# A change to a kernel

A Trainium2 kernel in raw Bass for eight cores. Each change is traced through the code before it is run; then its result is given, and at the end why.

## The inputs

From the reference program:

~~~python
kernel_name = 'mk_conv_seq_d1_conv_nchw512_aa349c'
_drawn_inputs = setup_inputs
def setup_inputs(seed: int = 0):
    np.random.seed(seed)
    _w = jnp.asarray
    def _rec_inputs():
        import jax
        import jax.numpy as jnp
        _gk = jax.random.key(seed)
        x = -0.000125 + 0.9999 * jax.random.normal(jax.random.fold_in(_gk, 1), (4, 512, 128, 128), jnp.float32)
        return x
    x = _rec_inputs()
    def _L0_conv_setup():
        import jax, jax.numpy as jnp
        import numpy as np
        DIM = 512
        NB = 8
        BS = DIM // NB
        MODES = (64, 33)
        LAM = 0.01
        B, H, W = (4, 128, 128)
        def _complex_linear(zr, zi, wr, wi, br, bi):
            yr = jnp.einsum('bhwni,nij->bhwnj', zr, wr) - jnp.einsum('bhwni,nij->bhwnj', zi, wi) + br
            yi = jnp.einsum('bhwni,nij->bhwnj', zr, wi) + jnp.einsum('bhwni,nij->bhwnj', zi, wr) + bi
            return (yr, yi)
        def _softshrink(y, lam):
            return jnp.sign(y) * jnp.maximum(jnp.abs(y) - lam, 0.0)
        key = jax.random.key(seed)
        ks = jax.random.split(key, 10)
        f32 = jnp.float32
        return {'x': jax.random.normal(ks[0], (B, DIM, H, W), dtype=f32), 'w1_real': jax.random.normal(ks[1], (NB, BS, BS), dtype=f32) * 0.02, 'w1_imag': jax.random.normal(ks[2], (NB, BS, BS), dtype=f32) * 0.02, 'b1_real': jax.random.normal(ks[3], (NB, BS), dtype=f32) * 0.02, 'b1_imag': jax.random.normal(ks[4], (NB, BS), dtype=f32) * 0.02, 'w2_real': jax.random.normal(ks[5], (NB, BS, BS), dtype=f32) * 0.02, 'w2_imag': jax.random.normal(ks[6], (NB, BS, BS), dtype=f32) * 0.02, 'b2_real': jax.random.normal(ks[7], (NB, BS), dtype=f32) * 0.02, 'b2_imag': jax.random.normal(ks[8], (NB, BS), dtype=f32) * 0.02, 'fuse_w': jax.random.normal(ks[9], (DIM, DIM), dtype=f32) * 0.02}
    _L0_conv_all = _L0_conv_setup()
    _L0_conv_in = {k: v for k, v in _L0_conv_all.items() if k in ('w1_real', 'w1_imag', 'b1_real', 'b1_imag', 'w2_real', 'w2_imag', 'b2_real', 'b2_imag', 'fuse_w', )}
    del _L0_conv_all
    return {
        "x": x,
        "L0_conv_w1_real": _L0_conv_in["w1_real"],
        "L0_conv_w1_imag": _L0_conv_in["w1_imag"],
        "L0_conv_b1_real": _L0_conv_in["b1_real"],
        "L0_conv_b1_imag": _L0_conv_in["b1_imag"],
        "L0_conv_w2_real": _L0_conv_in["w2_real"],
        "L0_conv_w2_imag": _L0_conv_in["w2_imag"],
        "L0_conv_b2_real": _L0_conv_in["b2_real"],
        "L0_conv_b2_imag": _L0_conv_in["b2_imag"],
        "L0_conv_fuse_w": _L0_conv_in["fuse_w"],
    }
def setup_inputs(seed=0):
    import zlib
    import numpy as np
    out = dict(_drawn_inputs(seed))
    spreads = {}
    factors = {'L0_conv_w1_real': 8.0,
     'L0_conv_w1_imag': 8.0,
     'L0_conv_b1_real': 8.0,
     'L0_conv_b1_imag': 8.0,
     'L0_conv_w2_real': 8.0,
     'L0_conv_w2_imag': 8.0,
     'L0_conv_b2_real': 8.0,
     'L0_conv_b2_imag': 8.0}
    for name, (base, spread) in spreads.items():
        noise = np.random.default_rng([zlib.crc32(name.encode()), seed]).standard_normal(out[name].shape)
        drawn = base * np.exp(spread * noise) if base else spread * noise
        out[name] = jnp.asarray(drawn.astype(out[name].dtype))
    for name, factor in factors.items():
        out[name] = (out[name] * factor).astype(out[name].dtype)
    return out
~~~

## The kernel

This version passes the check below.

~~~python
from contextlib import ExitStack
import concourse.bass as bass
from concourse import mybir
B, C, H, W = 4, 512, 128, 128
NB, BS = 8, 64
KH, KW = 64, 33
LAM = 0.01
P = 128
CORES = 8
CB = C // P
HO = H * B // CORES
R2 = 2 * KW
SN = R2
NCONST = R2 + 5 * P
FIRST = CB - 1
XC = 16
XB = 4
X_CHUNKS = P // XC
S1_C = 8
S1_JOBS = P // S1_C
S2_JOBS = (KW + 7) // 8
LN = 352
L_JOBS = KH * KW // LN
T_JOBS = 5
KN = KW - 1
I1_KW = 4
I1_JOBS = KN // (2 * I1_KW)
EB = 4
MLP_ORDER = (("s2", 0), ("s2", 1), ("l1", 0), ("s2", 2), ("l1", 1), ("l2", 0), ("s2", 3),
             ("l1", 2), ("s2", 4), ("l2", 1), ("l1", 3), ("l2", 2), ("l1", 4), ("l2", 3), ("l1", 5),
             ("t", 0), ("t", 1), ("l2", 4), ("l2", 5))
I2_BEFORE = (("l1", 2), ("l2", 2), ("l2", 3))
ETB = 3
TH = 4
TP = TH * W
TILES = HO // TH
AHEAD = [(0, k) for k in range(FIRST)] + [(1, 0), (1, 1), (0, CB - 1), (1, 2)]
PIECES = AHEAD + [(m, k) for m in range(TILES) for k in range(CB) if (m, k) not in AHEAD]
TURN = {piece: n for n, piece in enumerate(PIECES)}
def forward_jobs():
    last = CB - 1
    jobs = [("s1", j, 0) for j in range(S1_JOBS)]
    def last_rows_back(cb):
        return [("i1", 3, cb), ("i0", 0, cb)]
    for cb in range(CB):
        next_s1 = iter([("s1", j, cb + 1) for j in range(S1_JOBS)] if cb < last else [])
        def some_s1(n=1):
            return [job for _, job in zip(range(n), next_s1)]
        for stage, j in MLP_ORDER:
            if cb == last and (stage, j) in I2_BEFORE:
                jobs.append(("i2", I2_BEFORE.index((stage, j)), cb))
            if (stage, j) == ("s2", 0) or stage in ("l1", "l2"):
                jobs += some_s1()
            jobs.append((stage, j, cb))
            if cb == last and (stage, j) == ("s2", 0):
                jobs += last_rows_back(cb - 1)
        if cb < last:
            jobs += [("i1", 0, cb)] + some_s1() + [("i1", 1, cb), ("t", 2, cb), ("t", 3, cb), ("t", 4, cb)]
            jobs += some_s1(S1_JOBS) + [("i1", 2, cb)] + (last_rows_back(cb) if cb < last - 1 else [])
        else:
            jobs += [("i1", 0, cb), ("i1", 1, cb), ("t", 2, cb), ("t", 3, cb), ("t", 4, cb), ("i1", 2, cb)] + last_rows_back(cb)
            jobs += [("mix", 0, cb)] + [("i2", j, cb) for j in range(FIRST, len(AHEAD))] + [("mix", 1, cb)]
    return jobs
def slots():
    free, slot_of, before, user = [0, 1, 2, 3], [], [], {}
    for n, (stage, _, _) in enumerate(JOBS):
        slot = free.pop(0)
        if stage != "mix":
            free.append(slot)
        slot_of.append(slot)
        before.append(user.get(slot))
        user[slot] = n
    return slot_of, before, free
JOBS = forward_jobs()
SLOT, BEFORE, I2_SLOTS = slots()
DONE = {job: n + 1 for n, job in enumerate(JOBS)}
def spectral_mix(nc, xw, xp, mlp, bias, fuse_t, const, out, spill):
    fp32 = mybir.dt.float32
    fp32r = mybir.dt.float32r
    ALU = mybir.AluOpType
    ACT = mybir.ActivationFunctionType
    spill_store = spill.rearrange("k h (r m) c -> k (h r) m c", r=2)
    spill_load = spill.rearrange("k h m c -> k m h c")
    with ExitStack() as ctx:
        def sb(name, shape, dt=fp32):
            return ctx.enter_context(nc.sbuf_tensor(name, shape, dt))
        def sem(name):
            return ctx.enter_context(nc.semaphore(name))
        cst = sb("cst", [P, NCONST])
        f_w = cst[:, 0:SN]
        f_hr, f_hi, g_h, g_w, ident = [cst[:, R2 + P * n:R2 + P * (n + 1)] for n in range(5)]
        g_parts = sb("g_parts", [P, 2, W], fp32r)
        fuse_raw = sb("fuse_raw", [P, CB, C])
        fuse_hi = sb("fuse_hi", [P, CB, C], fp32r)
        fuse_lo = sb("fuse_lo", [P, CB, C], fp32r)
        mlp_w = sb("mlp_w", [P, 2, 4, P])
        mlp_b = sb("mlp_b", [P, 4])
        shrink_b = sb("shrink_b", [P, 2, 2])
        zero = sb("zero", [P, 4, BS])
        xbuf = sb("xbuf", [P, XB, XC * H])
        xc = xbuf[:, :, :].rearrange("p n (c h) -> p n c h", h=H)
        xt = xbuf[:, :, :].rearrange("p n (k q) -> p n k q", k=CB)
        modes = sb("modes", [P, 2, KW * KH])
        modes_k = modes[:, :, :].rearrange("p g (m k) -> p g m k", k=KH)
        shrunk = sb("shrunk", [P, 2, 2, 2, LN])
        with nc.sbuf_tensor("V", [P, KW, P], fp32) as V:
            pass
        sb("V_first", [P, KW * P - 4 * LN])
        hid = sb("hid", [P, 2, 2, LN])
        E_hi = sb("E_hi", [P, EB, 2 * I1_KW, P], fp32r)
        E_lo = sb("E_lo", [P, EB, 2 * I1_KW, P], fp32r)
        e0 = sb("e0", [P, CB, HO])
        with nc.sbuf_tensor("Bw", [P, 2, R2, P], fp32) as Bw:
            pass
        et, u_hi, u_lo = [], [], []
        for m in range(2):
            et.append(sb(f"et{m}", [P, TH, C], fp32r))
        u_hi.append(sb("u_hi0", [P, CB, TP], fp32r))
        u_lo.append(sb("u_lo0", [P, CB, TP], fp32r))
        sb("Bw_rest0", [P, P * R2 - 2 * (TH * C + CB * TP)])
        et.append(sb("et2", [P, TH, C], fp32r))
        u_hi.append(sb("u_hi1", [P, CB, TP], fp32r))
        u_lo.append(sb("u_lo1", [P, CB, TP], fp32r))
        ot_even = sb("ot_even", [P, CB, TP])
        sb("Bw_rest1", [P, P * R2 - TH * C - 3 * CB * TP])
        modes_flat = modes[:, :, :].rearrange("p g n -> p (g n)")
        u_odd, ot_odd = [modes_flat[:, n * CB * TP:(n + 1) * CB * TP].rearrange("p (k q) -> p k q", q=TP) for n in range(2)]
        u = [fuse_raw[:, :, :], u_odd]
        ot = [ot_even[:, :, :], ot_odd]
        ps = ctx.enter_context(nc.psum_tensor("ps", [P, 8, 512], fp32))
        def bank(n, half):
            return ps[:, 2 * SLOT[n] + half, :]
        def s1_out(n, half):
            return bank(n, half)[:, 0:4 * SN].rearrange("p (c m) -> p m c", m=SN)[:, 0:R2, :]
        def slot(n, p0):
            return ps[p0:p0 + 64, 2 * SLOT[n]:2 * SLOT[n] + 2, :].rearrange("p a n -> p (a n)")
        def i2_out(m, k):
            turn = TURN[m, k]
            slot = SLOT[JOBS.index(("i2", turn, CB - 1))] if turn < len(AHEAD) else I2_SLOTS[(turn - len(AHEAD)) % 2]
            return ps[:, 2 * slot:2 * slot + 2, :].rearrange("p a n -> p (a n)").rearrange("p (h g w) -> p h g w", g=2, w=W)
        def mix_out(o):
            return bank(JOBS.index(("mix", o // 2, CB - 1)), o % 2)
        f_w_in, const_in, g_hi_ready, g_ready = sem("f_w_in"), sem("const_in"), sem("g_hi_ready"), sem("g_ready")
        fuse_in, fuse_hi_ready, fuse_lo_ready = sem("fuse_in"), sem("fuse_hi_ready"), sem("fuse_lo_ready")
        zeroed, w_in, b_in, wneg_ready = sem("zeroed"), sem("w_in"), sem("b_in"), sem("wneg_ready")
        negb_ready, shrink_b_ready = sem("negb_ready"), sem("shrink_b_ready")
        x_first_in = sem("x_first_in")
        x_in = [sem(f"x_in{n}") for n in range(XB)]
        job_done = sem("job_done")
        PER = {"b_act": S1_JOBS, "b_dve": S1_JOBS, "z_act": S2_JOBS, "z_dve": S2_JOBS, "h_act": L_JOBS, "y_act": L_JOBS,
               "v_act": T_JOBS - 1, "v_dve": T_JOBS, "e0_act": 1, "e_act": I1_JOBS, "e_dve": I1_JOBS, "u_ready": 0}
        evac = {n: sem(n) for n in PER}
        pos_ready, d_ready = sem("pos_ready"), sem("d_ready")
        SPILLS = 2 * 16
        spilled = [sem(f"spilled{n}") for n in range(EB)]
        head_spilled = sem("head_spilled")
        et_in = [sem(f"et_in{n}") for n in range(ETB)]
        et_early_in = [sem(f"et_early_in{n}") for n in range(ETB)]
        et_third_in = [sem(f"et_third_in{n}") for n in range(2)]
        i2_done, mix_done = sem("i2_done"), sem("mix_done")
        ux_ready, u_ready, uhi_ready, ulo_ready = sem("ux_ready"), evac["u_ready"], sem("uhi_ready"), sem("ulo_ready")
        out_ready = sem("out_ready")
        stored = [sem(f"stored{n}") for n in range(2)]
        block = ctx.enter_context(nc.Block())
        def spilled_modes(eng, s):
            eng.wait_ge(spilled[s % EB], (s // EB + 1) * SPILLS)
        def spilled_blocks(eng, blocks):
            for s in range(blocks * I1_JOBS - EB, blocks * I1_JOBS):
                spilled_modes(eng, s)
        def et_loads(m):
            return 1 + m // ETB * CB
        def tile_in(eng, m):
            eng.wait_ge(x_in[m % XB], (CB * X_CHUNKS // XB + m // XB + 1) * 16)
        @block.sync
        def _(sp):
            sp.dma_start(cst[:, 0:SN], const[:, 0:SN]).then_inc(f_w_in, 16)
            for half in range(2):
                part = slice(half * S1_C * H, (half + 1) * S1_C * H)
                sp.dma_start(xbuf[:, 0, part], xw[0, :, part]).then_inc(x_in[0] if half else x_first_in, 16)
            def spill_modes(cb, j, rows, done):
                s = cb * I1_JOBS + j
                for part, (E, ready) in enumerate(((E_hi, "e_act"), (E_lo, "e_dve"))):
                    sp.wait_ge(evac[ready], s + 1)
                    m, p0, p1 = part * KN + 2 * I1_KW * j, 2 * rows.start, 2 * rows.stop
                    sp.dma_start(spill_store[cb, p0:p1, m:m + 2 * I1_KW, :].rearrange("p m c -> p (m c)"),
                                 E[p0:p1, s % EB, :, :].bitcast(fp32).rearrange("p m c -> p (m c)")).then_inc(done, 16)
            def load_modes(m, k, done):
                sp.dma_start(et[m % ETB][:, :, k * P:(k + 1) * P].bitcast(fp32), spill_load[k, :, m * TH:(m + 1) * TH, :]).then_inc(done, 16)
            def load_chunk(q):
                sp.dma_start(xbuf[:, q % XB, :], xw[q, :, :]).then_inc(x_in[q % XB], 16)
            def load_tile(m):
                sp.dma_start(xbuf[:, m % XB, :], xp[m, :, :]).then_inc(x_in[m % XB], 16)
            load_chunk(1)
            sp.dma_start(cst[:, SN:NCONST], const[:, SN:NCONST]).then_inc(const_in, 16)
            for q in range(2, XB):
                load_chunk(q)
            for stage, j, cb in JOBS:
                if stage == "s1" and (j + 1) * S1_C % XC == 0:
                    q = cb * X_CHUNKS + (j + 1) * S1_C // XC - 1 + XB
                    sp.wait_ge(job_done, DONE[stage, j, cb])
                    if q < CB * X_CHUNKS:
                        load_chunk(q)
                    else:
                        load_tile(q - CB * X_CHUNKS)
                    if q == 2 * X_CHUNKS:
                        sp.dma_start(fuse_raw[:, :, :], fuse_t.rearrange("(k c) o -> c k o", c=P)).then_inc(fuse_in, 16)
                elif stage == "i1" and cb < FIRST:
                    spill_modes(cb, j, range(HO), spilled[j % EB])
                elif (stage, j, cb) == ("s2", S2_JOBS - 1, CB - 2):
                    sp.wait_ge(job_done, DONE[stage, j, cb])
                    spilled_blocks(sp, FIRST - 1)
                    for m in range(2):
                        for k in range(FIRST - 1):
                            load_modes(m, k, et_early_in[m])
                elif (stage, j, cb) == ("s2", 1, CB - 1):
                    spilled_blocks(sp, FIRST)
                    for m in range(2):
                        load_modes(m, FIRST - 1, et_third_in[m])
                elif (stage, j, cb) == ("s2", S2_JOBS - 1, CB - 1):
                    sp.wait_ge(job_done, DONE[stage, j, cb])
                    for k in range(FIRST):
                        load_modes(2, k, et_early_in[2])
            head, tail = range(2 * TH), range(2 * TH, HO)
            for j in range(I1_JOBS - 2):
                spill_modes(CB - 1, j, range(HO), spilled[j % EB])
            for j in range(I1_JOBS - 2, I1_JOBS):
                spill_modes(CB - 1, j, head, head_spilled)
            for j in range(I1_JOBS - 2):
                spilled_modes(sp, FIRST * I1_JOBS + j)
            sp.wait_ge(head_spilled, 2 * SPILLS)
            for m in range(2):
                load_modes(m, FIRST, et_in[m])
            for j in range(I1_JOBS - 2, I1_JOBS):
                spill_modes(CB - 1, j, tail, spilled[j % EB])
            spilled_blocks(sp, CB)
            load_modes(2, FIRST, et_in[2])
            def store(m, k0, k1):
                sp.wait_ge(out_ready, m * CB + k1)
                sp.dma_start(out[m, :, k0 * TP:k1 * TP], ot[m % 2][:, k0:k1, :].rearrange("p k q -> p (k q)")).then_inc(stored[m % 2], 16)
            for m in range(ETB, TILES):
                if m == ETB:
                    sp.wait_ge(job_done, DONE["i2", TURN[0, CB - 1], CB - 1])
                elif m > ETB:
                    sp.wait_ge(i2_done, TURN[m - ETB, CB - 1] + 1 - len(AHEAD))
                for k in range(CB):
                    load_modes(m, k, et_in[m % ETB])
                if m >= XB:
                    store(m - XB, 0, CB)
                    load_tile(m)
            for m in range(TILES - XB, TILES - 1):
                store(m, 0, CB)
            for k in range(CB):
                store(TILES - 1, k, k + 1)
            for n in range(2):
                sp.wait_ge(stored[n], (TILES // 2 + (n == (TILES - 1) % 2) * (CB - 1)) * 16)
        @block.tensor
        def _(pe):
            mm = nc.tensor.matmul
            def taken(stage, j, cb):
                n = j + 1
                counts = {"s1": {"b_act": n, "b_dve": n}, "s2": {"z_act": n, "z_dve": n}, "l1": {"h_act": n}, "l2": {"y_act": n},
                          "t": {"v_act": min(n, T_JOBS - 1), "v_dve": n}, "i0": {"e0_act": n}, "i1": {"e_dve": n}, "i2": {"u_ready": n}, "mix": {}}[stage]
                return {name: cb * PER[name] + v for name, v in counts.items()}
            def inverse_w(m, k):
                turn = TURN[m, k]
                if turn == 0:
                    pe.wait_ge(g_ready, 1)
                if m < 2 and k < FIRST - 1:
                    pe.wait_ge(et_early_in[m], (FIRST - 1) * 16)
                elif m < 2 and k < FIRST:
                    pe.wait_ge(et_third_in[m], 16)
                elif m < ETB and k < FIRST:
                    pe.wait_ge(et_early_in[m], FIRST * 16)
                else:
                    pe.wait_ge(et_in[m % ETB], et_loads(m) * 16)
                if turn >= len(AHEAD) + 2:
                    pe.wait_ge(u_ready, turn - 1)
                for h in range(TH):
                    last = mm(i2_out(m, k)[:, h, :, :], et[m % ETB][:, h, k * P:(k + 1) * P], g_parts[:, :, :], start=True, stop=True)
                return last
            def mix(m, o, k):
                w_hi, w_lo = fuse_hi[:, k, o * P:(o + 1) * P], fuse_lo[:, k, o * P:(o + 1) * P]
                mm(mix_out(o), w_hi, u_hi[m % 2][:, k, :], start=(k == 0), stop=False)
                mm(mix_out(o), w_hi, u_lo[m % 2][:, k, :], start=False, stop=False)
                return mm(mix_out(o), w_lo, u_hi[m % 2][:, k, :], start=False, stop=(k == CB - 1))
            def parts_ready(m, k):
                pe.wait_ge(uhi_ready, TURN[m, k] + 1)
                pe.wait_ge(ulo_ready, TURN[m, k] + 1)
            def forward_job(n, stage, j, cb):
                def wait_for(inputs):
                    before = taken(*JOBS[BEFORE[n]]) if BEFORE[n] is not None else {}
                    for name in {**before, **inputs}:
                        pe.wait_ge(evac[name], max(before.get(name, 0), inputs.get(name, 0)))
                if stage == "s1":
                    wait_for({})
                    q, c0 = cb * X_CHUNKS + j * S1_C // XC, j * S1_C % XC
                    if q == 0 and c0 == 0:
                        pe.wait_ge(x_first_in, 16)
                    elif q == 0 or c0 == 0:
                        pe.wait_ge(x_in[q % XB], (q // XB + 1) * 16)
                    for i in range(S1_C):
                        for h0 in (0, H // 2):
                            last = mm(bank(n, i // 4)[h0:h0 + H // 2, (i % 4) * SN:(i % 4 + 1) * SN],
                                      xc[:, q % XB, c0 + i, h0:h0 + H // 2], f_w, start=True, stop=True)
                elif stage == "s2":
                    wait_for(taken("s1", S1_JOBS - 1, cb))
                    if j == 0 and cb == 0:
                        pe.wait_ge(const_in, 16)
                    for i in range(min(8, KW - 8 * j)):
                        kw = 8 * j + i
                        o = bank(n, i // 4)[:, (i % 4) * P:(i % 4 + 1) * P]
                        real_only = kw == KN
                        last = mm(o, Bw[:, cb % 2, kw, :], f_hr, start=True, stop=real_only)
                        if not real_only:
                            last = mm(o, Bw[:, cb % 2, KW + kw, :], f_hi, start=False, stop=True)
                elif stage in ("l1", "l2"):
                    if stage == "l1":
                        layer, src = 0, modes[:, :, j * LN:(j + 1) * LN]
                        wait_for(taken("s2", ((j + 1) * LN - 1) // KH // 8, cb))
                    else:
                        layer, src = 2, hid[:, j % 2, :, :]
                        wait_for(taken("l1", j, cb))
                    if j == 0:
                        pe.wait_ge(wneg_ready, cb + 1)
                    for i in range(2):
                        last = mm(bank(n, i)[:, 0:LN], mlp_w[:, cb % 2, layer + i, :], src[:, i, :], start=True, stop=True)
                elif stage == "t":
                    wait_for({})
                    if j % 2 == 0:
                        pe.wait_ge(d_ready, cb * L_JOBS - (-min(16 * (j // 2 + 1), KW) * KH // LN))
                    cols = [(j % 2, 16 * (j // 2) + 2 * i) for i in range(8)] if j < T_JOBS - 1 else [(0, KW - 2), (1, KW - 2)]
                    for i, (g, kw) in enumerate(cols):
                        last = nc.tensor.transpose(bank(n, i // 4)[:, (i % 4) * P:(i % 4 + 1) * P],
                                                   modes[:, g, kw * KH:(kw + 2) * KH], ident)
                elif stage == "i0":
                    wait_for(taken("t", T_JOBS - 1, cb))
                    last = mm(bank(n, 0)[:, 0:P], V[:, KN, :], g_h, start=True, stop=True)
                elif stage == "i2":
                    wait_for({})
                    last = inverse_w(*PIECES[j])
                elif stage == "mix":
                    wait_for({})
                    if j == 0:
                        pe.wait_ge(fuse_hi_ready, 1)
                        pe.wait_ge(fuse_lo_ready, 1)
                    for k in range(FIRST):
                        parts_ready(0, k)
                    for o in (2 * j, 2 * j + 1):
                        for k in range(FIRST):
                            last = mix(0, o, k)
                else:
                    kw0 = 2 * I1_KW * j
                    wait_for(taken("t", 2 * (kw0 // 16) + 1, cb))
                    for i in range(2):
                        last = mm(bank(n, i), g_h, V[:, kw0 + i * I1_KW:kw0 + (i + 1) * I1_KW, :], start=True, stop=True)
                last.then_inc(job_done, 1)
            pe.wait_ge(f_w_in, 16)
            for n, job in enumerate(JOBS):
                forward_job(n, *job)
            for slot in I2_SLOTS:
                n = max(n for n in range(len(JOBS)) if SLOT[n] == slot)
                for name, v in taken(*JOBS[n]).items():
                    pe.wait_ge(evac[name], v)
            for m in range(TILES):
                for o in range(CB):
                    if m + 1 < TILES and (m + 1, o) not in AHEAD:
                        inverse_w(m + 1, o).then_inc(i2_done, 1)
                    if m == 0:
                        if o == 0:
                            parts_ready(0, CB - 1)
                        mix(0, o, CB - 1).then_inc(mix_done, 1)
                        continue
                    pe.wait_ge(out_ready, (m - 1) * CB + o + 1)
                    for k in range(CB):
                        if o == 0:
                            parts_ready(m, k)
                        last = mix(m, o, k)
                    last.then_inc(mix_done, 1)
        @block.scalar
        def _(act):
            copy = nc.scalar.activation
            def raise_u(m, k):
                act.wait_ge(u_ready, TURN[m, k] + 1)
                if m >= 2:
                    act.wait_ge(mix_done, (m - 1) * CB)
                copy(u_hi[m % 2][:, k, :], u[m % 2][:, k, :], ACT.Copy).then_inc(uhi_ready, 1)
            def forward_job(n, stage, j, cb):
                if stage == "mix":
                    return
                if stage == "i2":
                    if j >= FIRST:
                        raise_u(*PIECES[j])
                    elif j:
                        raise_u(*PIECES[j - 1])
                    return
                act.wait_ge(job_done, DONE[stage, j, cb])
                if stage == "s1":
                    copy(Bw[:, cb % 2, :, S1_C * j:S1_C * j + 4], s1_out(n, 0), ACT.Copy).then_inc(evac["b_act"], 1)
                elif stage == "s2":
                    z = slot(n, 0).rearrange("p (m r h) -> p r m h", r=2, h=KH)
                    m = min(8, KW - 8 * j)
                    copy(modes_k[0:64, 0, 8 * j:8 * j + m, :], z[:, 0, 0:m, :], ACT.Copy)
                    copy(modes_k[64:128, 0, 8 * j:8 * j + m, :], z[:, 1, 0:m, :], ACT.Copy).then_inc(evac["z_act"], 1)
                elif stage == "l1":
                    if j == 0:
                        act.wait_ge(b_in, (cb + 1) * 16)
                    copy(hid[:, j % 2, 0, :], bank(n, 0)[:, 0:LN], ACT.Gelu, bias=mlp_b[:, 0:1])
                    copy(hid[:, j % 2, 1, :], bank(n, 1)[:, 0:LN], ACT.Gelu, bias=mlp_b[:, 1:2]).then_inc(evac["h_act"], 1)
                elif stage == "l2":
                    step = cb * L_JOBS + j
                    if step >= 2:
                        act.wait_ge(d_ready, step - 1)
                    if j == 0:
                        act.wait_ge(shrink_b_ready, cb + 1)
                    for sign in range(2):
                        for i in range(2):
                            last = copy(shrunk[:, j % 2, sign, i, :], bank(n, i)[:, 0:LN], ACT.Relu, scale=1.0 - 2 * sign,
                                        bias=shrink_b[:, sign, i:i + 1])
                    last.then_inc(evac["y_act"], 1)
                elif stage == "t":
                    if j < T_JOBS - 1:
                        m, c = 16 * (j // 2), BS * (j % 2)
                        d = slot(n, 0).rearrange("p (i r c) -> p i r c", r=2, c=BS)
                        copy(V[0:64, m:m + 16:2, c:c + BS], d[:, :, 0, :], ACT.Copy)
                        copy(V[64:128, m:m + 16:2, c:c + BS], d[:, :, 1, :], ACT.Copy).then_inc(evac["v_act"], 1)
                elif stage == "i0":
                    copy(e0[:, cb, :], bank(n, 0)[:, 0:P:2], ACT.Copy, scale=1.0 / W).then_inc(evac["e0_act"], 1)
                else:
                    s = cb * I1_JOBS + j
                    if s >= EB:
                        spilled_modes(act, s - EB)
                    both = ps[:, 2 * SLOT[n]:2 * SLOT[n] + 2, :].rearrange("p a (m c) -> p (a m) c", c=P)
                    copy(E_hi[:, s % EB, :, :], both, ACT.Copy).then_inc(evac["e_act"], 1)
                    if (j, cb) == (2, CB - 1):
                        raise_u(0, FIRST - 1)
            for n, job in enumerate(JOBS):
                if job == ("s1", S1_JOBS - 1, 0):
                    act.wait_ge(const_in, 16)
                    copy(g_parts[:, 0, :], g_w, ACT.Copy).then_inc(g_hi_ready, 1)
                if job == ("s2", 0, 2):
                    act.wait_ge(fuse_in, 16)
                    copy(fuse_hi[:, :, :], fuse_raw[:, :, :], ACT.Copy).then_inc(fuse_hi_ready, 1)
                forward_job(n, *job)
            for m, k in PIECES[len(AHEAD):]:
                raise_u(m, k)
        @block.vector
        def _(dve):
            copy = nc.vector.tensor_copy
            def form_u(m, k, ahead=False):
                s = TURN[m, k]
                if ahead:
                    dve.wait_ge(job_done, DONE["i2", s, CB - 1])
                else:
                    dve.wait_ge(i2_done, s + 1 - len(AHEAD))
                if s == 0:
                    dve.wait_ge(fuse_lo_ready, 1)
                if k == 0:
                    tile_in(dve, m)
                if (m, k) in ((0, 0), (0, FIRST)):
                    dve.wait_ge(evac["e0_act"], CB if k else FIRST)
                if m >= 2:
                    dve.wait_ge(uhi_ready, TURN[m - 2, k] + 1)
                    dve.wait_ge(ulo_ready, TURN[m - 2, k] + 1)
                rows = u[m % 2][:, k, :].rearrange("p (h w) -> p h w", w=W)
                x_in_tile = xt[:, m % XB, k, :].rearrange("p (h w) -> p h w", w=W)
                for h in range(TH):
                    last = nc.vector.scalar_tensor_tensor(rows[:, h, :], i2_out(m, k)[:, h, 0, :], e0[:, k, m * TH + h:m * TH + h + 1],
                                                          x_in_tile[:, h, :], ALU.add, ALU.add)
                last.then_inc(ux_ready, 1)
                dve.wait_ge(ux_ready, s + 1)
                nc.vector.tensor_tensor(rows, i2_out(m, k)[:, :, 1, :], rows, ALU.add).then_inc(u_ready, 1)
            def forward_job(n, stage, j, cb):
                if stage in ("i0", "mix", "l1"):
                    return
                if stage == "i2":
                    form_u(*PIECES[j], ahead=True)
                    return
                if stage == "l2":
                    step = cb * L_JOBS + j
                    dve.wait_ge(evac["y_act"], step + 1)
                    z = modes[:, :, j * LN:(j + 1) * LN]
                    nc.vector.tensor_tensor(z, shrunk[:, j % 2, 0, :, :], z, ALU.subtract).then_inc(pos_ready, 1)
                    dve.wait_ge(pos_ready, step + 1)
                    nc.vector.tensor_tensor(z, z, shrunk[:, j % 2, 1, :, :], ALU.subtract).then_inc(d_ready, 1)
                    return
                if stage == "i1":
                    s = cb * I1_JOBS + j
                    dve.wait_ge(evac["e_act"], s + 1)
                    if s >= EB:
                        spilled_modes(dve, s - EB)
                    both = ps[:, 2 * SLOT[n]:2 * SLOT[n] + 2, :].rearrange("p a (m c) -> p (a m) c", c=P)
                    nc.vector.tensor_tensor(E_lo[:, s % EB, :, :], both, E_hi[:, s % EB, :, :].bitcast(fp32),
                                            ALU.subtract).then_inc(evac["e_dve"], 1)
                    return
                dve.wait_ge(job_done, DONE[stage, j, cb])
                if stage == "s1":
                    copy(Bw[:, cb % 2, :, S1_C * j + 4:S1_C * j + 8], s1_out(n, 1)).then_inc(evac["b_dve"], 1)
                elif stage == "s2":
                    z = slot(n, 64).rearrange("p (m r h) -> p r m h", r=2, h=KH)
                    m = min(8, KW - 8 * j)
                    copy(modes_k[0:64, 1, 8 * j:8 * j + m, :], z[:, 0, 0:m, :])
                    copy(modes_k[64:128, 1, 8 * j:8 * j + m, :], z[:, 1, 0:m, :]).then_inc(evac["z_dve"], 1)
                else:
                    d = slot(n, 64).rearrange("p (i r c) -> p i r c", r=2, c=BS)
                    if j < T_JOBS - 1:
                        m, c = 16 * (j // 2), BS * (j % 2)
                        copy(V[0:64, m + 1:m + 16:2, c:c + BS], d[:, :, 0, :])
                        copy(V[64:128, m + 1:m + 16:2, c:c + BS], d[:, :, 1, :]).then_inc(evac["v_dve"], 1)
                    else:
                        v = V[:, KW - 1, :].rearrange("p (i c) -> p i c", c=BS)
                        copy(v[0:64], d[:, 0:2, 0, :])
                        copy(v[64:128], d[:, 0:2, 1, :]).then_inc(evac["v_dve"], 1)
            for n, job in enumerate(JOBS):
                if job == ("s2", 0, 0):
                    dve.wait_ge(g_hi_ready, 1)
                    nc.vector.tensor_tensor(g_parts[:, 1, :], g_w, g_parts[:, 0, :].bitcast(fp32), ALU.subtract).then_inc(g_ready, 1)
                if job == ("l1", 0, 2):
                    dve.wait_ge(fuse_hi_ready, 1)
                    nc.vector.tensor_tensor(fuse_lo[:, :, :], fuse_raw[:, :, :], fuse_hi[:, :, :].bitcast(fp32),
                                            ALU.subtract).then_inc(fuse_lo_ready, 1)
                forward_job(n, *job)
            def finish(m, o):
                if m >= 2 and o == 0:
                    dve.wait_ge(stored[m % 2], m // 2 * 16)
                dve.wait_ge(mix_done, m * CB + o + 1)
                nc.vector.tensor_tensor(ot[m % 2][:, o, :], mix_out(o), xt[:, m % XB, o, :], ALU.add).then_inc(out_ready, 1)
            for m in range(TILES):
                for k in range(CB):
                    if m + 1 < TILES and (m + 1, k) not in AHEAD:
                        form_u(m + 1, k)
                    if k:
                        finish(m, k - 1)
                finish(m, CB - 1)
        @block.gpsimd
        def _(pool):
            nc.gpsimd.memset(zero[:, :, :], 0.0).then_inc(zeroed, 1)
            pool.wait_ge(zeroed, 1)
            def load_mlp(cb):
                w = mlp_w[:, cb % 2, :, :]
                if cb >= 2:
                    pool.wait_ge(evac["y_act"], (cb - 1) * L_JOBS)
                pool.dma_start(w, mlp[cb, :, :, :]).then_inc(w_in, 16)
                pool.wait_ge(w_in, cb * 16 + 16)
                if cb:
                    pool.wait_ge(shrink_b_ready, cb)
                nc.gpsimd.tensor_tensor(w[64:128, :, 0:BS], zero[64:128, :, :], w[64:128, :, 0:BS],
                                        ALU.subtract).then_inc(wneg_ready, 1)
                if cb:
                    pool.wait_ge(evac["y_act"], cb * L_JOBS)
                pool.dma_start(mlp_b[:, :], bias[cb, :, :]).then_inc(b_in, 16)
                pool.wait_ge(b_in, cb * 16 + 16)
                pool.wait_ge(wneg_ready, cb + 1)
                nc.gpsimd.tensor_tensor(shrink_b[:, 1, :], zero[:, 0, 0:2], mlp_b[:, 2:4], ALU.subtract).then_inc(negb_ready, 1)
                nc.gpsimd.tensor_scalar(shrink_b[:, 0, :], mlp_b[:, 2:4], LAM, None, ALU.subtract)
                pool.wait_ge(negb_ready, cb + 1)
                nc.gpsimd.tensor_scalar(shrink_b[:, 1, :], shrink_b[:, 1, :], LAM, None, ALU.subtract).then_inc(shrink_b_ready, 1)
            for cb in range(CB):
                load_mlp(cb)
            for m, k in PIECES:
                pool.wait_ge(uhi_ready, TURN[m, k] + 1)
                if m >= 2:
                    pool.wait_ge(mix_done, (m - 1) * CB)
                nc.gpsimd.tensor_tensor(u_lo[m % 2][:, k, :], u[m % 2][:, k, :], u_hi[m % 2][:, k, :].bitcast(fp32),
                                        ALU.subtract).then_inc(ulo_ready, 1)
def transform_tables(shift):
    import numpy as np
    rows = (np.arange(H) + shift) % H
    t = 2 * np.pi * np.outer(rows, np.arange(KH)) / H
    f = 2 * np.pi * np.outer(np.arange(W), np.roll(np.arange(KW), -1)) / W
    back_h = t[0:HO].T
    back_w = f[:, :KN].T
    g_h = np.stack([np.concatenate([np.cos(back_h), -np.sin(back_h)], 0), np.concatenate([np.sin(back_h), np.cos(back_h)], 0)], 2)
    g_w = np.concatenate([np.cos(back_w), np.cos(back_w), -np.sin(back_w), -np.sin(back_w)], 0) * 2 / H
    parts = [np.concatenate([np.cos(f), -np.sin(f)], 1) / W,
             np.concatenate([np.cos(t), -np.sin(t)], 1), np.concatenate([np.sin(t), np.cos(t)], 1),
             g_h.reshape(P, P), g_w, np.eye(P)]
    return np.concatenate(parts, 1).astype(np.float32)
def kernel(x, L0_conv_w1_real, L0_conv_w1_imag, L0_conv_b1_real, L0_conv_b1_imag,
           L0_conv_w2_real, L0_conv_w2_imag, L0_conv_b2_real, L0_conv_b2_imag, L0_conv_fuse_w):
    import numpy as np
    import concourse.bacc as bacc
    from concourse.bass_utils import run_bass_kernel_spmd
    def stacked(wr, wi):
        wr, wi = np.asarray(wr), np.asarray(wi)
        return np.concatenate([np.concatenate([wr, wi], 2), np.concatenate([wi, wr], 2)], 1)
    layers = [stacked(L0_conv_w1_real, L0_conv_w1_imag), stacked(L0_conv_w2_real, L0_conv_w2_imag)]
    mlp = np.stack([w.reshape(CB, 2, P, P) for w in layers], 1).transpose(0, 3, 1, 2, 4).reshape(CB, P, 4, P)
    biases = [np.concatenate([np.asarray(r), np.asarray(i)], 1) for r, i in
              ((L0_conv_b1_real, L0_conv_b1_imag), (L0_conv_b2_real, L0_conv_b2_imag))]
    bias = np.stack([v.reshape(CB, 2, P) for v in biases], 1).transpose(0, 3, 1, 2).reshape(CB, P, 4)
    shared = {"mlp": np.ascontiguousarray(mlp), "bias": np.ascontiguousarray(bias),
              "fuse_t": np.ascontiguousarray(np.asarray(L0_conv_fuse_w).T)}
    x = np.asarray(x)
    in_maps = []
    for core in range(CORES):
        image, shift = core // 2, core % 2 * HO
        rolled = np.concatenate([x[image][:, shift:], x[image][:, :shift]], 1)
        xw = rolled.reshape(CB * X_CHUNKS, XC, H, W).transpose(0, 3, 1, 2).reshape(CB * X_CHUNKS, W, XC * H)
        xp = rolled[:, 0:HO].reshape(CB, P, TILES, TP).transpose(2, 1, 0, 3).reshape(TILES, P, CB * TP)
        in_maps.append({"xw": np.ascontiguousarray(xw), "xp": np.ascontiguousarray(xp), **shared, "const": transform_tables(shift)})
    nc = bacc.Bacc("TRN2", target_bir_lowering=False, num_devices=CORES)
    aps = [nc.dram_tensor(n, a.shape, mybir.dt.float32, kind="ExternalInput").ap() for n, a in in_maps[0].items()]
    out = nc.dram_tensor("out", (TILES, P, CB * TP), mybir.dt.float32, kind="ExternalOutput").ap()
    spill = nc.dram_tensor("spill", (CB, HO, 4 * KN, P), mybir.dt.float32, kind="Internal").ap()
    spectral_mix(nc, *aps, out, spill)
    r = run_bass_kernel_spmd(nc, in_maps, core_ids=list(range(CORES)))
    halves = [r.results[core]["out"].reshape(TILES, P, CB, TP).transpose(2, 1, 0, 3).reshape(C, HO, W) for core in range(CORES)]
    return np.stack([np.concatenate(halves[2 * b:2 * b + 2], 1) for b in range(B)])
~~~

## The check

Each version is built for the chip and then run in the instruction-level simulator with its race detector on. The run must end, and the outputs must be finite and agree with the reference within bounds. A version can fail by a data race, a semaphore race, a deadlock, NaN or inf, wrong values, a read of memory that it has not written, or a refusal by the build. The simulator fills memory that was never written with NaN and refuses most reads of bytes that still belong to an earlier tile.

## Change 1, to the kernel above

~~~diff
--- before.py
+++ after.py
@@ -18,7 +18,8 @@
 X_CHUNKS = P // XC
 S1_C = 8
 S1_JOBS = P // S1_C
-S2_JOBS = (KW + 7) // 8
+S2_JOBS = 6
+L_PAIRS = 3
 LN = 352
 L_JOBS = KH * KW // LN
 T_JOBS = 5
@@ -27,26 +28,47 @@
 I1_JOBS = KN // (2 * I1_KW)
 EB = 4
 MLP_ORDER = (("s2", 0), ("s2", 1), ("l1", 0), ("s2", 2), ("l1", 1), ("l2", 0), ("s2", 3),
-             ("l1", 2), ("s2", 4), ("l2", 1), ("l1", 3), ("l2", 2), ("l1", 4), ("l2", 3), ("l1", 5),
-             ("t", 0), ("t", 1), ("l2", 4), ("l2", 5))
+             ("l1", 2), ("s2", 4), ("l2", 1), ("l1", 3), ("s2", 5), ("l2", 2), ("l1", 4), ("l2", 3), ("t", 0), ("l1", 5),
+             ("l2", 4), ("t", 1), ("l2", 5))
+FIRST_ORDER = (("s1", 8), ("s2", 0), ("s1", 2), ("s2", 1), ("s1", 1), ("s2", 2), ("l1", 0), ("s1", 1), ("l1", 1), ("l2", 0),
+               ("s1", 1), ("l1", 2), ("l2", 1), ("s1", 1), ("l2", 2), ("s1", 2),
+               ("s2", 3), ("s2", 4), ("next", 1), ("l1", 3), ("next", 1), ("s2", 5), ("l1", 4), ("next", 2), ("l2", 3),
+               ("next", 2), ("l1", 5), ("next", 1), ("l2", 4), ("t", 0), ("next", 2), ("l2", 5), ("next", 1), ("t", 1), ("next", 2))
 I2_BEFORE = (("l1", 2), ("l2", 2), ("l2", 3))
 ETB = 3
 TH = 4
 TP = TH * W
 TILES = HO // TH
+def s2_part(cb, j):
+    return (j // 3, j % 3) if cb == 0 else (j % 2, j // 2)
+def mlp_part(cb, j):
+    return (j // L_PAIRS, j % L_PAIRS) if cb == 0 else (j % 2, j // 2)
+def s2_job(cb, g, a):
+    return 3 * g + a if cb == 0 else 2 * a + g
+def mlp_job(cb, g, p):
+    return L_PAIRS * g + p if cb == 0 else 2 * p + g
 AHEAD = [(0, k) for k in range(FIRST)] + [(1, 0), (1, 1), (0, CB - 1), (1, 2)]
 PIECES = AHEAD + [(m, k) for m in range(TILES) for k in range(CB) if (m, k) not in AHEAD]
 TURN = {piece: n for n, piece in enumerate(PIECES)}
 def forward_jobs():
     last = CB - 1
-    jobs = [("s1", j, 0) for j in range(S1_JOBS)]
+    jobs = []
+    first_s1 = iter([("s1", j, 0) for j in range(S1_JOBS)])
     def last_rows_back(cb):
         return [("i1", 3, cb), ("i0", 0, cb)]
     for cb in range(CB):
         next_s1 = iter([("s1", j, cb + 1) for j in range(S1_JOBS)] if cb < last else [])
         def some_s1(n=1):
             return [job for _, job in zip(range(n), next_s1)]
-        for stage, j in MLP_ORDER:
+        for stage, j in FIRST_ORDER if cb == 0 else MLP_ORDER:
+            if cb == 0:
+                if stage == "s1":
+                    jobs += [job for _, job in zip(range(j), first_s1)]
+                elif stage == "next":
+                    jobs += some_s1(j)
+                else:
+                    jobs.append((stage, j, cb))
+                continue
             if cb == last and (stage, j) in I2_BEFORE:
                 jobs.append(("i2", I2_BEFORE.index((stage, j)), cb))
             if (stage, j) == ("s2", 0) or stage in ("l1", "l2"):
@@ -110,7 +132,7 @@
         E_hi = sb("E_hi", [P, EB, 2 * I1_KW, P], fp32r)
         E_lo = sb("E_lo", [P, EB, 2 * I1_KW, P], fp32r)
         e0 = sb("e0", [P, CB, HO])
-        with nc.sbuf_tensor("Bw", [P, 2, R2, P], fp32) as Bw:
+        with nc.sbuf_tensor("Bw", [P, 2, 2, R2, BS], fp32) as Bw:
             pass
         et, u_hi, u_lo = [], [], []
         for m in range(2):
@@ -132,6 +154,8 @@
             return ps[:, 2 * SLOT[n] + half, :]
         def s1_out(n, half):
             return bank(n, half)[:, 0:4 * SN].rearrange("p (c m) -> p m c", m=SN)[:, 0:R2, :]
+        def chunks(n):
+            return ps[:, 2 * SLOT[n]:2 * SLOT[n] + 2, 0:LN]
         def slot(n, p0):
             return ps[p0:p0 + 64, 2 * SLOT[n]:2 * SLOT[n] + 2, :].rearrange("p a n -> p (a n)")
         def i2_out(m, k):
@@ -303,31 +327,35 @@
                             last = mm(bank(n, i // 4)[h0:h0 + H // 2, (i % 4) * SN:(i % 4 + 1) * SN],
                                       xc[:, q % XB, c0 + i, h0:h0 + H // 2], f_w, start=True, stop=True)
                 elif stage == "s2":
-                    wait_for(taken("s1", S1_JOBS - 1, cb))
+                    g, a = s2_part(cb, j)
+                    wait_for(taken("s1", (g + 1) * BS // S1_C - 1, cb))
                     if j == 0 and cb == 0:
                         pe.wait_ge(const_in, 16)
-                    for i in range(min(8, KW - 8 * j)):
-                        kw = 8 * j + i
-                        o = bank(n, i // 4)[:, (i % 4) * P:(i % 4 + 1) * P]
-                        real_only = kw == KN
-                        last = mm(o, Bw[:, cb % 2, kw, :], f_hr, start=True, stop=real_only)
-                        if not real_only:
-                            last = mm(o, Bw[:, cb % 2, KW + kw, :], f_hi, start=False, stop=True)
+                    def pair(m):
+                        return Bw[:, cb % 2, g, m:m + 2, :].rearrange("p m c -> p (m c)")
+                    if a < 2:
+                        for i in range(8):
+                            kw, o = 16 * a + 2 * i, bank(n, i // 4)[:, (i % 4) * P:(i % 4 + 1) * P]
+                            mm(o, pair(kw), f_hr, start=True, stop=False)
+                            last = mm(o, pair(KW + kw), f_hi, start=False, stop=True)
+                    else:
+                        last = mm(bank(n, 0)[0:BS, 0:P], Bw[:, cb % 2, g, KN, :], f_hr, start=True, stop=True)
                 elif stage in ("l1", "l2"):
+                    g, p = mlp_part(cb, j)
                     if stage == "l1":
-                        layer, src = 0, modes[:, :, j * LN:(j + 1) * LN]
-                        wait_for(taken("s2", ((j + 1) * LN - 1) // KH // 8, cb))
+                        layer, src = 0, modes[:, g, 2 * p * LN:2 * (p + 1) * LN].rearrange("p (i n) -> p i n", n=LN)
+                        wait_for(taken("s2", s2_job(cb, g, p), cb))
                     else:
                         layer, src = 2, hid[:, j % 2, :, :]
                         wait_for(taken("l1", j, cb))
                     if j == 0:
                         pe.wait_ge(wneg_ready, cb + 1)
                     for i in range(2):
-                        last = mm(bank(n, i)[:, 0:LN], mlp_w[:, cb % 2, layer + i, :], src[:, i, :], start=True, stop=True)
+                        last = mm(bank(n, i)[:, 0:LN], mlp_w[:, cb % 2, layer + g, :], src[:, i, :], start=True, stop=True)
                 elif stage == "t":
                     wait_for({})
-                    if j % 2 == 0:
-                        pe.wait_ge(d_ready, cb * L_JOBS - (-min(16 * (j // 2 + 1), KW) * KH // LN))
+                    g, p = (j % 2, j // 2 + 1) if j < T_JOBS - 1 else (1, L_PAIRS - 1)
+                    pe.wait_ge(d_ready, cb * L_JOBS + mlp_job(cb, g, p) + 1)
                     cols = [(j % 2, 16 * (j // 2) + 2 * i) for i in range(8)] if j < T_JOBS - 1 else [(0, KW - 2), (1, KW - 2)]
                     for i, (g, kw) in enumerate(cols):
                         last = nc.tensor.transpose(bank(n, i // 4)[:, (i % 4) * P:(i % 4 + 1) * P],
@@ -395,27 +423,29 @@
                     return
                 act.wait_ge(job_done, DONE[stage, j, cb])
                 if stage == "s1":
-                    copy(Bw[:, cb % 2, :, S1_C * j:S1_C * j + 4], s1_out(n, 0), ACT.Copy).then_inc(evac["b_act"], 1)
+                    copy(Bw[:, cb % 2, S1_C * j // BS, :, S1_C * j % BS:S1_C * j % BS + 4], s1_out(n, 0), ACT.Copy).then_inc(evac["b_act"], 1)
                 elif stage == "s2":
+                    g, a = s2_part(cb, j)
                     z = slot(n, 0).rearrange("p (m r h) -> p r m h", r=2, h=KH)
-                    m = min(8, KW - 8 * j)
-                    copy(modes_k[0:64, 0, 8 * j:8 * j + m, :], z[:, 0, 0:m, :], ACT.Copy)
-                    copy(modes_k[64:128, 0, 8 * j:8 * j + m, :], z[:, 1, 0:m, :], ACT.Copy).then_inc(evac["z_act"], 1)
+                    if a < 2:
+                        copy(modes_k[0:64, g, 16 * a:16 * a + 16:2, :], z[:, 0, :, :], ACT.Copy)
+                        copy(modes_k[64:128, g, 16 * a:16 * a + 16:2, :], z[:, 1, :, :], ACT.Copy).then_inc(evac["z_act"], 1)
+                    else:
+                        copy(modes_k[0:64, g, KN, :], z[:, 0, 0, :], ACT.Copy).then_inc(evac["z_act"], 1)
                 elif stage == "l1":
                     if j == 0:
                         act.wait_ge(b_in, (cb + 1) * 16)
-                    copy(hid[:, j % 2, 0, :], bank(n, 0)[:, 0:LN], ACT.Gelu, bias=mlp_b[:, 0:1])
-                    copy(hid[:, j % 2, 1, :], bank(n, 1)[:, 0:LN], ACT.Gelu, bias=mlp_b[:, 1:2]).then_inc(evac["h_act"], 1)
+                    g, _ = mlp_part(cb, j)
+                    copy(hid[:, j % 2, :, :], chunks(n), ACT.Gelu, bias=mlp_b[:, g:g + 1]).then_inc(evac["h_act"], 1)
                 elif stage == "l2":
                     step = cb * L_JOBS + j
                     if step >= 2:
                         act.wait_ge(d_ready, step - 1)
                     if j == 0:
                         act.wait_ge(shrink_b_ready, cb + 1)
+                    g, _ = mlp_part(cb, j)
                     for sign in range(2):
-                        for i in range(2):
-                            last = copy(shrunk[:, j % 2, sign, i, :], bank(n, i)[:, 0:LN], ACT.Relu, scale=1.0 - 2 * sign,
-                                        bias=shrink_b[:, sign, i:i + 1])
+                        last = copy(shrunk[:, j % 2, sign, :, :], chunks(n), ACT.Relu, scale=1.0 - 2 * sign, bias=shrink_b[:, sign, g:g + 1])
                     last.then_inc(evac["y_act"], 1)
                 elif stage == "t":
                     if j < T_JOBS - 1:
@@ -434,7 +464,7 @@
                     if (j, cb) == (2, CB - 1):
                         raise_u(0, FIRST - 1)
             for n, job in enumerate(JOBS):
-                if job == ("s1", S1_JOBS - 1, 0):
+                if job == ("t", 0, 0):
                     act.wait_ge(const_in, 16)
                     copy(g_parts[:, 0, :], g_w, ACT.Copy).then_inc(g_hi_ready, 1)
                 if job == ("s2", 0, 2):
@@ -478,7 +508,8 @@
                 if stage == "l2":
                     step = cb * L_JOBS + j
                     dve.wait_ge(evac["y_act"], step + 1)
-                    z = modes[:, :, j * LN:(j + 1) * LN]
+                    g, p = mlp_part(cb, j)
+                    z = modes[:, g, 2 * p * LN:2 * (p + 1) * LN].rearrange("p (i n) -> p i n", n=LN)
                     nc.vector.tensor_tensor(z, shrunk[:, j % 2, 0, :, :], z, ALU.subtract).then_inc(pos_ready, 1)
                     dve.wait_ge(pos_ready, step + 1)
                     nc.vector.tensor_tensor(z, z, shrunk[:, j % 2, 1, :, :], ALU.subtract).then_inc(d_ready, 1)
@@ -494,12 +525,16 @@
                     return
                 dve.wait_ge(job_done, DONE[stage, j, cb])
                 if stage == "s1":
-                    copy(Bw[:, cb % 2, :, S1_C * j + 4:S1_C * j + 8], s1_out(n, 1)).then_inc(evac["b_dve"], 1)
+                    copy(Bw[:, cb % 2, S1_C * j // BS, :, S1_C * j % BS + 4:S1_C * j % BS + 8], s1_out(n, 1)).then_inc(evac["b_dve"], 1)
                 elif stage == "s2":
-                    z = slot(n, 64).rearrange("p (m r h) -> p r m h", r=2, h=KH)
-                    m = min(8, KW - 8 * j)
-                    copy(modes_k[0:64, 1, 8 * j:8 * j + m, :], z[:, 0, 0:m, :])
-                    copy(modes_k[64:128, 1, 8 * j:8 * j + m, :], z[:, 1, 0:m, :]).then_inc(evac["z_dve"], 1)
+                    g, a = s2_part(cb, j)
+                    if a < 2:
+                        z = slot(n, 64).rearrange("p (m r h) -> p r m h", r=2, h=KH)
+                        copy(modes_k[0:64, g, 16 * a + 1:16 * a + 16:2, :], z[:, 0, :, :])
+                        copy(modes_k[64:128, g, 16 * a + 1:16 * a + 16:2, :], z[:, 1, :, :]).then_inc(evac["z_dve"], 1)
+                    else:
+                        z = slot(n, 0).rearrange("p (m r h) -> p r m h", r=2, h=KH)
+                        copy(modes_k[64:128, g, KN, :], z[:, 1, 0, :]).then_inc(evac["z_dve"], 1)
                 else:
                     d = slot(n, 64).rearrange("p (i r c) -> p i r c", r=2, c=BS)
                     if j < T_JOBS - 1:
@@ -511,7 +546,7 @@
                         copy(v[0:64], d[:, 0:2, 0, :])
                         copy(v[64:128], d[:, 0:2, 1, :]).then_inc(evac["v_dve"], 1)
             for n, job in enumerate(JOBS):
-                if job == ("s2", 0, 0):
+                if job == ("t", 1, 0):
                     dve.wait_ge(g_hi_ready, 1)
                     nc.vector.tensor_tensor(g_parts[:, 1, :], g_w, g_parts[:, 0, :].bitcast(fp32), ALU.subtract).then_inc(g_ready, 1)
                 if job == ("l1", 0, 2):
~~~

### Trace

1. The diff, in order.
 - Constants: `S2_JOBS` goes from 5 to 6, `L_PAIRS = 3` is new, and `PER` for `z_act`/`z_dve` follows.
 - `MLP_ORDER` gains `("s2", 5)` and moves `("t", 0)`, `("t", 1)`. `FIRST_ORDER` serves cb 0 only. Four index helpers are added.
 - `forward_jobs` interleaves s1 of cb 0 with MLP work; slots follow through `slots()`.
 - `Bw` becomes `[P, 2, 2, R2, BS]`; `chunks(n)` is a two-bank view.
 - PE: s2 packs two kw of one group, with a 64-row job for kw 32. l1/l2 take one group and 704 columns. t has new `d_ready` counts.
 - ACT and DVE: s1, s2, l1 and l2 evacuations are re-indexed, and the `g_parts` work moves to t 0 / t 1.

2. Job lists. `FIRST_ORDER` s1 counts are 8+2+1+1+1+1+2 = 16, all before `("s2", 3)`. The "next" counts are 1+1+2+2+1+2+1+2 = 12, and the later `some_s1()` and `some_s1(S1_JOBS)` give the remaining 4. Each stage keeps j ascending in both lists, so `cb * PER[name] + n` still counts evacuations. The three `I2_BEFORE` keys are in `MLP_ORDER`.

3. Is `Bw` ready for s2? At cb 0, j = 0 gives g 0, and the wait is s1 job 64/8 - 1 = 7: b counts of 8. j = 3 gives g 1 and waits for 16. s1 job 8 writes group 1, columns 0:4 and 4:8, while s2 0 reads group 0: disjoint. For cb 1, j = 1 waits for 32. The halves are 66*128 = 8448 floats as before, so the overlay with `et`/`u_hi` keeps its bounds. SP loads `et[0]`, `et[1]` after `DONE["s2", 5, 2]`, the last s2 of cb 2 in the list. `et[2]` is loaded after s2 5 of cb 3. Both close on those waits.

4. s2 values. `pair(kw)` flattens two kw by 64 channels, so output partitions 0:64 carry even kw and 64:128 odd. For a = 1, i = 7, kw = 30, `pair(63)` reads rows 63 and 64 of 66. ACT stores `16:32:2`, eight rows; DVE stores `17:32:2`, eight. Row 32 comes from a = 2: real in columns 0:64, imaginary in 64:128 of the bank. ACT fills `modes_k[0:64, g, 32]`, DVE `modes_k[64:128, g, 32]`. Nothing in `modes` is left unwritten.

5. l1/l2. p = 0 covers kw 0..10, p = 1 covers 11..21, p = 2 covers 22..32; these need a = 0, 1, 2. At cb 0, l1 4 is (1,1) and waits for s2 job 4. At cb 1, l1 5 is (1,2) and waits for job 5, hence a count of 12. Weight `layer + g`, bias `g:g + 1` and `shrink_b[:, sign, g:g + 1]` all select the same group. `chunks(n)` is `[P, 2, 352]`, equal to `hid[:, j % 2, :, :]`.

6. Could `hid` be overwritten early? l1 j reuses the half of l2 j-2. In `FIRST_ORDER`, l2 0 precedes l1 2, l2 1 and 2 precede l1 3 and 4, and l2 3 precedes l1 5. `MLP_ORDER` keeps the same. `hid` occupies V floats 2816..4223, rows 22..32. The early t 0 and t 1 write rows 0..15 only. t 2 is issued after l2 5, so its evacuations follow the last `hid` read. i1 3 and i0 of cb 2 precede l1 0 of cb 3.

7. t counts. t 0 reads group 0, kw 0..15, and so needs pair 1. At cb 0 that is job 1, a count of 2; at cb 1 it is job 2, 6+3 = 9. t 1 at cb 0 needs job 4, a count of 5, and stands after l2 5. t 2 at cb 0 waits for 3, t 3 and t 4 for 6. At cb 3, t 1 waits for 18+4 = 22, and l2 3 precedes it. No wait asks for a later PE job.

8. `g_parts`. ACT increments `g_hi_ready` before its t 0 evacuation, and DVE waits for it before t 1. The first consumer is i2 0 with `g_ready`. DVE is not needed for ACT to reach that line beyond completed l2 work: no cycle.

9. Which banks do ACT and DVE read together? s1: ACT reads half 0, DVE half 1. i1: DVE waits on `e_act`. l1 and l2 are read by ACT alone. s2 with a < 2: ACT reads partitions 0:64 and DVE 64:128, so quadrants differ. t 0..3 split the same way.

10. Now s2 with a = 2. PE writes `bank(n, 0)[0:BS, 0:P]`, partitions 0:64. ACT runs `copy(modes_k[0:64, g, KN, :], z[:, 0, 0, :], ACT.Copy)` with `z = slot(n, 0)`: bank 2*SLOT[n], partitions 0:64, columns 0:64. DVE sets `z = slot(n, 0)` too and runs `copy(modes_k[64:128, g, KN, :], z[:, 1, 0, :])`: the same bank, partitions 0:64, columns 64:128. The columns are disjoint, but bank and quadrants 0 and 1 are shared.

11. Is there an order between them? Both engines do only `wait_ge(job_done, DONE[stage, j, cb])` for that job. ACT then increments `z_act`, which DVE never waits on; DVE increments `z_dve`, which ACT never waits on. At cb 0, j = 2 the previous job on both is s1 9 or a neighbouring s2, which also gives no edge after the s2 2 matmul. Both may start on the same increment. "PSUM — Partial Sum Buffer" in the Trainium skill states that two engines on one bank and quadrant at once raise `PSUM_COLLISION`, ScalarE read with VectorE read included, even on disjoint columns. The old last s2 job used a full 128-row matmul, which let DVE read partitions 64:128; the 64-row form removes that separation. It recurs for j = 2 and 5 at cb 0 and for j = 4 and 5 later.

12. Slot reuse. A later user of the slot waits for both `z_act` and `z_dve`, which orders PE behind both readers but not the readers against each other. The mix slots and `I2_SLOTS` derive from the new list, and the evac waits before the final loop use its last users.

13. Forecast. Index maps, overlay and counts close. The one open place is the kw 32 evacuation: two engines released by the same increment, reading one bank in the same quadrants with no edge. It is met first at `("s2", 2, 0)`. As both accesses are reads, a detector that tracks only byte conflicts would let it through, and that is the remaining chance of a pass. A PSUM bank conflict is the likelier result.

Verdict before the run: it fails with a data race (chance of passing: 33 in 100).

### Result

The version failed with a data race.

~~~text
PsumBankConflict: PSUM bank conflict (core 0): Activation READ(ps) and the earlier DVE READ(ps) both use PSUM bank 2, partitions 0-31, and nothing orders them: the earlier instruction is DVE instruction #16 and engine Activation is only synchronized with DVE instructions through #11.
Prior Instruction I-4382 : DVE TensorCopy wait:S[job_done]>=14 out=[dt.float32@modes_set+272384:[[4224, 64], [1, 64]]] in=[dt.float32@ps_set+1088:[[4096, 64], [1, 64]]]  update:S[z_dve]++1
Current Instruction I-3746 : ACT Activation wait:S[job_done]>=14 out=[dt.float32@modes_set+2048:[[4224, 64], [1, 64]]] in=[dt.float32@ps_set+1024:[[4096, 64], [1, 64]], 0, 1, 0] func=ActivationFunctionType.Copy  update:S[z_act]++1
~~~

## Trying a fix

Steps 10 and 11 found it. `job_done>=14` is `DONE["s2", 2, 0]`, slot 1, hence bank 2: ACT reads from `ps_set+1024`, DVE, its #16, from `ps_set+1088`. A repair must order the two readers. DVE can wait for this job's `z_act`, leaving the layout alone.

~~~diff
--- before.py
+++ after.py
@@ -535,4 +535,5 @@
                     else:
                         z = slot(n, 0).rearrange("p (m r h) -> p r m h", r=2, h=KH)
+                        dve.wait_ge(evac["z_act"], cb * S2_JOBS + j + 1)
                         copy(modes_k[64:128, g, KN, :], z[:, 1, 0, :]).then_inc(evac["z_dve"], 1)
                 else:
~~~

Each stage keeps j ascending, so `cb * S2_JOBS + j + 1` is ACT's increment for this very job, and later `z_act` increments follow it on the same engine. All eight kw 32 jobs pass through this branch. The new wait could close a cycle, but ACT reaches that copy needing only DVE work that stands earlier in `JOBS`. The larger risk is a fault past job 14 that the first stop hid; the index maps and overlays show none. Chance of passing: 88 in 100.

The patched version passed the check.

The pass confirms that the wait orders the two reads at all eight kw 32 jobs and closes no cycle; it was not run on a chip. It cures the fault and keeps the change, giving up the overlap of these two small evacuations. "A repair must order the two readers" is too strict: putting the imaginary half into `bank(n, 1)`, for DVE to read there, would separate them without an order.

## Why change 1 failed

The deciding rule is on the Trainium skill's PSUM page and is enforced by the check: two engines may not use one bank and quadrant at once, even to read disjoint columns. In the passing kernel, kw 32 filled all 128 partitions and DVE read 64:128, in other quadrants.

A chip would be harmed when the reads overlap: by that page such readers raise `PSUM_COLLISION` and mostly get wrong data. Not run.

The trace in hindsight. The forecast before the first run was right. Steps 10 and 11 decided it.

Step 11 is false where it says "the previous job on both is s1 9 or a neighbouring s2": `FIRST_ORDER` has issued s1 0 to 9, then s2 1, then s1 10, so at cb 0, j = 2 the previous job is s1 10. The finding does not rest on it. Step 8 is too narrow where it says that ACT needs nothing of DVE "beyond completed l2 work": PE also waits for `b_dve` and `z_dve` before the jobs ahead of t 0. Those evacuations stand earlier in DVE's list than its wait for `g_hi_ready`, so there is still no cycle.

The result settles the doubt in step 13: the detector does report two reads of disjoint columns. It also confirms that step's place, the first kw 32 job. The patched version's pass showed no second fault behind the first and agrees with the closings in steps 2 to 9.

To carry over. When a change narrows a matmul's output to fewer partitions and ACT and DVE both evacuate it, check that they still read different PSUM banks or different 32-partition quadrants, or are ordered; disjoint columns do not suffice, even for reads.
